# A change to a kernel

A Trainium2 kernel in raw Bass. Each change is traced through the code before it is run; then its result is given, and at the end why.

## The inputs

From the reference program:

~~~python
kernel_name = 'mk_conv_seq_d2_conv_nchw512_579db4'
~~~

The reference program's inputs, by name, type and shape:

~~~text
x: float32 [8, 512, 128, 128]
L0_conv_w_down: float32 [256, 2, 3, 3]
L0_conv_w_conv: float32 [8, 2]
L0_conv_w_up: float32 [512]
L1_conv_w_guide: float32 [128, 512]
L1_conv_w_fuse: float32 [512, 128]
L1_conv_bn_gamma: float32 [512]
L1_conv_bn_beta: float32 [512]
L1_conv_bn_mean: float32 [512]
L1_conv_bn_var: float32 [512]
~~~

## The kernel

This version passes the check below. Parts that the changes do not touch are left out, as marked.

~~~python
from contextlib import ExitStack
import concourse.bass as bass
import numpy as np
from concourse import mybir
F32 = mybir.dt.float32
BF16 = mybir.dt.bfloat16
ALU = mybir.AluOpType
ACT = mybir.ActivationFunctionType
AX = mybir.AxisListType
ds = bass.ds
P = 128
B, CH, H, W = 8, 512, 128, 128
HC, WC = H // 2, W // 2
PX = HC * WC
TILES = CH // 2 // P
XR = 16
CR = XR // 2
S = H // XR
SLOTS = 3
U = S // 2
STEPS = TILES * S
CN = CR * WC
K, N = 8, 2
KM_ITERS, EM_ITERS = 10, 10
EPS, BN_EPS = 1e-6, 1e-5
CHUNKS = PX // P
FEAT = 2 * K + 1
TAPS = [(ky, kx) for ky in (1, 2) for kx in (1, 0, 2)] + [(0, kx) for kx in (1, 0, 2)]
TAPS_DVE = [(1, 2), (2, 1), (2, 2), (0, 1)]
G = P // 2
LINES = XR + 2
C_ID, C_U, C_FIRST, C_LAST = 0, 128, 256, 384
C_SEED, C_TRI, C_IOTA, C_PREF = 512, 528, 592, 600
C_FY = 608
C_SEL = C_FY + S * LINES
C_MC = C_SEL + G
C_MF = C_MC + 8
C_ALL = C_MF + 2 * K
UP = (2 * HC) / (HC - 0.5)
PS_CONV, PS_T, PS_UP, PS_GRAM, PS_SMALL = 0, 1, 3, 4, 7
SM_SUM, SM_BLK, SM_Y1, SM_Y2 = 256, 296, 320, 328
GROUPS = 4
GC = CHUNKS // GROUPS
def shape_constants():
    def coords(n_in, n_out):
        at = np.linspace(0.0, n_in - 1.0, n_out).astype(np.float32)
        low = np.floor(at).astype(np.int64)
        return low, np.minimum(low + 1, n_in - 1), (at - low.astype(np.float32)).astype(np.float32)
# ... lines 49 to 57 left out
    for y in range(H):
        s, r = divmod(y, XR)
        low = CR * s + (r + 1) // 2 - 1
        upper = {int(y0[y]) - 1: np.float32(1), int(y0[y]): fy[y]}
        assert low in upper or (int(y0[y]) == low + 1 and not fy[y])
        c[:, C_FY + LINES * s + r + 1] = upper.get(low, 1)
    c[0, C_FIRST:C_FIRST + P] = 1
# ... lines 65 to 74 left out
def build(nc, x, w_down, w_conv, w_up, w_guide, w_guide_x, w_fuse, bn, consts, out):
    with ExitStack() as ctx:
        def sb(name, shape, dt=F32):
            return ctx.enter_context(nc.sbuf_tensor(name, shape, dt))
        def sem(name):
            return ctx.enter_context(nc.semaphore(name))
# ... lines 81 to 86 left out
        above = sb("above", [P, WC])
        taps = sb("taps", [P, 2 * TILES, len(TAPS), G])
        junk = sb("junk", [P, XR * W], BF16)
        cst = sb("cst", [P, C_ALL])
# ... lines 91 to 112 left out
        member = sb("member", [P, TILES, K])
        member_n = sb("member_n", [P, TILES, K])
        cnt = sb("cnt", [P, 3, K])
        c2 = sb("c2", [P, 2, K])
# ... lines 117 to 157 left out
        ps = ctx.enter_context(nc.psum_tensor("ps", [P, 8, 512], F32))
# ... lines 159 to 190 left out
        km_dve = sem("km_dve")
        km_pe = sem("km_pe")
        km_done = sem("km_done")
        v_ps = sem("v_ps")
        em_stat = sem("em_stat")
        em_stat_ps = sem("em_stat_ps")
        em_var = sem("em_var")
        em_logs = sem("em_logs")
        em_mix = sem("em_mix")
        em_coef = sem("em_coef")
        em_logp = sem("em_logp")
        em_exp = sem("em_exp")
        em_resp = sem("em_resp")
        em_blk = sem("em_blk")
        em_part = sem("em_part")
        em_sum = sem("em_sum")
        fin_dve = sem("fin_dve")
        fin_act = sem("fin_act")
        fin_pe = sem("fin_pe")
        params = sem("params")
        TABLE_DMAS, SETUP_DMAS = 2, 6
        xv = x.rearrange("b (t c i) (s r) w -> b t c i s (r w)", t=TILES, i=2, r=XR)
        xn = x.rearrange("b (t i c) (s r) w -> b t c i s (r w)", t=TILES, i=2, r=XR)
        ov = out.rearrange("b (t c i) (s r) w -> b t c i s (r w)", t=TILES, i=2, r=XR)
        def dram(view, b, t, s):
            return view[ds(b, 1), t, :, :, ds(s, 1), :].rearrange("a c i s f -> c (a i) (s f)")
        def dram_channel(view, b, t, s, i):
            return view[ds(b, 1), t, :, i, ds(s, 1), :].rearrange("a c s f -> c (a s f)")
        def stages(eng, stage_body):
            stage_body(0, 0, True, False, False)
            stage_body(1, 1, True, True, False)
            with eng.Fori(1, B // 2) as jj:
                for p in range(2):
                    stage_body(2 * jj + p, p, True, True, True)
            stage_body(B, 0, False, True, True)
            stage_body(B + 1, 1, False, False, True)
        def runs(em, eng, body, written_out=False, last_apart=False):
            if written_out:
                for t in range(TILES):
                    for u in range(U):
                        e = 2 * (U * t + u) - 2
                        phase = "none" if not em else "start" if e < 0 else \
                            "iterate" if e < EM_ITERS else "finish"
                        body(t, u, phase, e if phase == "iterate" else 0)
                return
            end = U - 1 if last_apart else U
            if not em:
                for t in range(TILES):
                    with eng.Fori(0, end) as u:
                        body(t, u, "none", 0)
                    for u in range(end, U):
                        body(t, u, "none", 0)
                return
            body(0, 0, "start", 0)
            with eng.Fori(1, end) as u:
                body(0, u, "iterate", 2 * u - 2)
            for u in range(end, U):
                body(0, u, "iterate", 2 * u - 2)
            with eng.Fori(0, 2) as u:
                body(1, u, "iterate", 2 * u + 2 * (U - 1))
            for u in range(2, U):
                body(1, u, "finish", 0)
        free_from_start = {"tensor": [*tp, *up_ps], "scalar": [*tc, conv_taken, conv_taken],
                           "vector": up_taken}
        def wait_all(eng, *waits):
            waits = [(s_, v if isinstance(v, int) else eng.snap(v)) for s_, v in waits
                     if not (isinstance(v, int) and v == 0)]
            for s_, v in waits:
                eng.wait_ge(s_, v)
            eng.sem_inc(passed)
        def diagonals(eng, t):
            sel = cst[:, C_SEL:C_SEL + G]
            for kt in range(2 * t, 2 * t + 2):
                for n, (ky, kx) in enumerate(TAPS):
                    k = 3 * ky + kx
                    if eng is nc.scalar:
                        eng.activation(taps[:, kt, n, :], sel, ACT.Copy, scale=wd[:, kt, k:k + 1])
                    else:
                        eng.tensor_scalar(taps[:, kt, n, :], sel, wd[:, kt, k:k + 1], None, ALU.mult)
            eng.drain().then_inc(taps_ready[t], 1)
        EARLY = 3
        def made_early(j, t, u, h):
            return isinstance(j, int) and j == 1 and t == 0 and 2 * u + h < EARLY
        def load(eng, b, t, s, h):
            eng.dma_start(xin[:, h, :, 1:XR + 1, :].rearrange("c i r w -> c i (r w)"),
                          dram(xn, b, t, s)).then_inc(x_in[h], 16)
        FULL = STEPS * (B - 2)
        def residual(o, i):
            n = o - FULL
            if n < 0:
                q, use = o % SLOTS, o // SLOTS
            else:
                q, use = n % (SLOTS + 2), n // (SLOTS + 2)
                if q >= SLOTS:
                    h = q - SLOTS
                    return xin[:, h, i, 1:, :], spare_in[h][i], 16 * use + 16, spare_stored[h][i]
                use += FULL // SLOTS
            return xres[:, q, i, :, :], xres_in[q][i], 16 * use + 16, stored[q][i]
        def conv_sum(do_out, h):
            return ps[:, PS_CONV if do_out or h == 0 else PS_UP, :].rearrange("c (r w) -> c r w", w=WC)
        def tap_input(h, i, ky, kx):
            rows = slice(ky, ky + XR - 1, 2)
            return xin[:, h, i, rows, 1:W - 2:2] if kx == 0 else xin[:, h, i, rows, kx - 1:W:2]
        def tap_part(h, i):
            return xres[:, h, i, 0:CN // W, :].rearrange("c r w -> c (r w)")
        block = ctx.enter_context(nc.Block())
        @block.sync
        def _(sp):
            sp.dma_start(cst[:, :], consts).then_inc(tables_in, 16)
            sp.dma_start(wd[:, :, :], w_down).then_inc(tables_in, 16)
            load(sp, 0, 0, 0, 0)
            load(sp, 0, 0, 1, 1)
            for tile, src in ((wc[:, :, :].rearrange("c k n -> c (k n)"), w_conv), (wu[:, :, :], w_up),
                              (wg[:, :, :], w_guide), (wgx[:, :, :], w_guide_x), (wf[:, :, :], w_fuse), (bnp[:, :, :], bn)):
                sp.dma_start(tile, src).then_inc(setup_in, 16)
            def reload(o):
                for i in range(2):
                    tile, landed, count, freed = residual(o, i)
                    if count > 16:
                        sp.wait_ge(freed, count - 16)
                    sp.dma_start(tile.rearrange("c r w -> c (r w)"),
                                 dram_channel(xv, o // STEPS, o % STEPS // S, o % S, i)).then_inc(landed, 16)
            def store(o):
                for i in range(2):
                    tile, landed, count, freed = residual(o, i)
                    sp.wait_ge(result[i], o + 1)
                    sp.dma_start(dram_channel(ov, o // STEPS, o % STEPS // S, o % S, i),
                                 tile.rearrange("c r w -> c (r w)")).then_inc(freed, 16)
            END = B * STEPS
            sp.wait_ge(km_done, 1)
            for o in range(SLOTS):
                reload(o)
            for o in range(END):
                if o == FULL:
                    sp.wait_ge(conv_ps, B * STEPS)
                    sp.wait_ge(xsummed, B * STEPS)
                    sp.wait_ge(halo, B * STEPS)
                    reload(o + SLOTS)
                    reload(o + SLOTS + 1)
                store(o)
                ahead = SLOTS - 1 if o <= FULL else SLOTS + 1
                if o > 0 and o + ahead < END:
                    reload(o + ahead)
            for o in range(END - SLOTS - 2, END):
                for i in range(2):
                    tile, landed, count, freed = residual(o, i)
                    sp.wait_ge(freed, count)
        @block.gpsimd
        def _(pool):
            pool.memset(ones[:, :], 1.0)
            pool.memset(lterm[:, :, K:K + 1], 0.0)
            for p in range(2):
                pool.memset(conv[:, p, TILES * PX:], 0.0)
            pool.drain().then_inc(pads_ready, 1)
            def halo_row(g, h, prev_count):
                wait_all(pool,
                         (conv_ps, g - 1),
                         (x_in[1 - h], prev_count))
                pool.tensor_copy(xin[:, h, :, 0, :], xin[:, 1 - h, :, XR, :]).then_inc(halo, 1)
            def halo_zero(g):
                if not (isinstance(g, int) and g == 0):
                    wait_all(pool,
                             (conv_ps, g - 1))
                pool.memset(xin[:, 0, :, 0, :], 0.0).then_inc(halo, 1)
            def em_coefficients(e, mix):
                pool.wait_ge(em_mix, mix + 1)
                pool.tensor_tensor(coef[:, :, 0:K], mu[:, :, 0:K], ivar[:, :, :], ALU.mult)
                pool.tensor_scalar(coef[:, :, K:2 * K], ivar[:, :, :], -0.5, None, ALU.mult)
                pool.tensor_tensor(lterm[:, :, 0:K], mu2[:, :, :], ivar[:, :, :], ALU.mult)
                pool.drain()
                pool.tensor_tensor(cdiff[:, :], coef[:, 1, :], coef[:, 0, :], ALU.subtract)
                pool.drain().then_inc(em_coef, 1)
            def stage_body(j, p, do_conv, do_em, do_out):
                def halo_of(t, u, h, top):
                    g = STEPS * j + S * t + 2 * u + h
                    landed = 8 * (STEPS * j + S * t) + 16 * u
                    if top and h == 0:
                        halo_zero(g)
                    else:
                        halo_row(g, h, landed + 16 * h)
                def sums_taken(n):
                    return EM_ITERS * (j - 1) + n if do_em else EM_ITERS * B
                def upsample_rows(t, u, h, top, sums):
                    o = STEPS * (j - 2) + S * t + 2 * u + h
# ... lines 375 to 377 left out
                    part_ = cst[:, ds(C_FY + LINES * (2 * u + h), LINES)].rearrange("c (k v) -> c k v", v=2)
                    if top and h == 0:
                        pool.memset(above[:, :], 0.0)
                        pool.drain()
# ... lines 382 to 394 left out
                def round_(t, u, top, em=None):
                    for h in range(2):
                        if do_out:
                            before = EM_ITERS if t == 1 else 0
                            upsample_rows(t, u, h, top, sums_taken(em + h if em is not None else before))
                        if do_conv:
                            halo_of(t, u, h, top)
                        if em is not None:
                            em_coefficients(EM_ITERS * (j - 1) + em + h, (EM_ITERS + 1) * (j - 1) + em + h)
                if do_out:
                    wait_all(pool, (conv_done, STEPS * (j - 1)))
                if not do_em:
                    for t in range(TILES):
                        round_(t, 0, True)
                        with pool.Fori(1, U) as u:
                            round_(t, u, False)
                    return
                round_(0, 0, True)
                with pool.Fori(1, U) as u:
                    round_(0, u, False, 2 * u - 2)
                round_(1, 0, True, 2 * (U - 1))
                round_(1, 1, False, 2 * U)
                for u in range(2, U):
                    round_(1, u, False)
            stage_body(0, 0, True, False, False)
            stage_body(1, 1, True, True, False)
            with pool.Fori(1, B // 2) as jj:
                for p in range(2):
                    stage_body(2 * jj + p, p, True, True, True)
            stage_body(B, 0, False, True, True)
            stage_body(B + 1, 1, False, False, True)
        @block.scalar
        def _(act):
            for free in free_from_start["scalar"]:
# ... lines 429 to 431 left out
            def k_means():
                def copy_round(q):
                    for h in range(2):
                        act.wait_ge(km_t[h], q + 1)
                        if not (isinstance(q, int) and q == 0):
                            act.wait_ge(km_g[h], q)
                        act.activation(xnormT[:, h, :], ps[:, PS_T + h, 0:TILES * P], ACT.Copy) \
                            .then_inc(km_c[h], 1)
                copy_round(0)
                with act.Fori(1, CHUNKS // 2) as q:
                    copy_round(q)
            def stage_body(j, p, do_conv, do_em, do_out):
                def step(t, u, h, phase, em, nxt):
                    g = STEPS * j + S * t + 2 * u + h
                    o = g - 2 * STEPS
                    if do_out:
                        act.wait_ge(up_ps[1], o + 1)
                        for i in range(2):
                            act.wait_ge(tp[i], o + 2)
                            act.activation(pairs[:, 4 * i:4 * i + 4, :].rearrange("c r w -> c (r w)"),
                                           ps[:, PS_T + i, :], ACT.Copy).then_inc(tc[i], 1)
                    if phase == "iterate":
                        e = EM_ITERS * (j - 1) + em + h
# ... lines 455 to 463 left out
                    if phase == "iterate":
                        act.wait_ge(em_logp, e + 1)
                        for n in range(N):
                            r = act.activation(resp[:, n, :], logp[:, n, :], ACT.Exp,
                                               scale=-1.0 if n == 0 else 1.0)
                        r.then_inc(em_exp, 1)
                    if phase == "finish" and (u, h) == (2, 0):
                        act.wait_ge(fin_dve, 3 * (j - 1) + 1)
                        act.activation(small[:, 3, :], small[:, 2, :], ACT.Exp, scale=-1.0) \
                            .then_inc(fin_act, 1)
                    if do_out:
                        for i in range(2):
                            tile, landed, count, freed = residual(o, i)
# ... lines 477 to 480 left out
                    if do_conv:
                        if do_out:
                            act.wait_ge(staged, o + 1)
                        act.wait_ge(conv_ps, g + 1)
                        if not do_em:
                            load_next(g, h, nxt)
                        act.activation(conv[:, p, ds(t * PX + CN * (2 * u + h), CN)],
                                       conv_sum(do_out, h).rearrange("c r w -> c (r w)"), ACT.Copy,
                                       accum_out=csum[:, p, t, ds(2 * u + h, 1)])
                        act.drain().then_inc(conv_taken, 1)
# ... lines 491 to 493 left out
                def load_next(g, h, nxt):
                    if nxt is not None:
                        nb, nt, nu = nxt
                        act.wait_ge(halo, g + 2)
                        load(act, j + nb, nt, 2 * nu + h, h)
                def following(t, u):
                    if isinstance(u, int) and u == U - 1:
                        if t + 1 < TILES:
                            return 0, t + 1, 0
                        return None if isinstance(j, int) and j == B - 1 else (1, 0, 0)
                    return 0, t, u + 1
                def round_(t, u, phase, em):
                    for h in range(2):
                        step(t, u, h, phase, em, following(t, u))
                if do_out:
                    act.wait_ge(params, j - 1)
                runs(do_em, act, round_, do_out, True)
            stage_body(0, 0, True, False, False)
            act.wait_ge(bn_var, 1)
            act.activation(inv_std[:, :], inv_std[:, :], ACT.Sqrt).then_inc(bn_root, 1)
            act.preload_act_table_set("natural_log_exp_and_others")
            k_means()
            stage_body(1, 1, True, True, False)
            for j in range(2, B):
                stage_body(j, j % 2, True, True, True)
            stage_body(B, 0, False, True, True)
            stage_body(B + 1, 1, False, False, True)
        @block.tensor
        def _(pe):
            for free in free_from_start["tensor"]:
                pe.sem_inc(free)
            def conv_taps(j, t, u, h, do_out, first=0, last=len(TAPS)):
                g = STEPS * j + S * t + 2 * u + h
                o = g - 2 * STEPS
                if first == 0:
                    pe.wait_ge(x_in[h], 8 * (STEPS * j + S * t) + 16 * u + 16)
                    pe.wait_ge(conv_taken, g + 2 if do_out else g + 1)
                acc = conv_sum(do_out, h)
                shared = isinstance(j, int) and j == 0
                if isinstance(j, int) and j == 0:
                    pe.wait_ge(taps_ready[t], 1)
                for n in range(first, last):
                    ky, kx = TAPS[n]
                    if ky == 0 and TAPS[n - 1][0] != 0:
                        pe.wait_ge(halo, g + 1)
                    if shared and (ky, kx) in TAPS_DVE:
                        continue
                    for i in range(2):
                        half = acc[G * i:G * (i + 1)]
                        mm = pe.matmul(half[:, :, 1:] if kx == 0 else half, taps[:, 2 * t + i, n, :],
                                       tap_input(h, i, ky, kx), start=n == 0, stop=n == len(TAPS) - 1 and not shared)
                if shared:
                    pe.wait_ge(dve_taps, g + 1)
                    for i in range(2):
                        mm = pe.matmul(acc[G * i:G * (i + 1)].rearrange("c r w -> c (r w)"), cst[:, C_SEL:C_SEL + G],
                                       tap_part(h, i), start=False, stop=True)
                if last == len(TAPS):
                    mm.then_inc(conv_ps, 1)
            def means(bank, p, weights, blocks):
                per = CN // P
                for c in range(per * blocks[0], per * blocks[1]):
                    for t in range(TILES):
                        m = pe.matmul(ps[:, bank, c * K:(c + 1) * K],
                                      conv[:, p, t * PX + c * P:t * PX + (c + 1) * P],
                                      weights[:, t, :], start=t == 0, stop=t == TILES - 1)
                return m
            def k_means():
                def turn(q, h, first=False):
                    pe.wait_ge(km_x, 2 * q + h + 1)
                    if not first:
                        pe.wait_ge(km_c[h], q)
                    for t in range(TILES):
                        m = pe.transpose(ps[:, PS_T + h, t * P:(t + 1) * P], xnorm[:, h, t, :], ident)
                    m.then_inc(km_t[h], 1)
                def gram_product(q, h, first=False, last=False):
                    pe.wait_ge(km_c[h], q + 1)
                    for a in range(TILES):
                        m = pe.matmul(ps[:, PS_GRAM + a, a * P:TILES * P], xnormT[:, h, a * P:(a + 1) * P],
                                      xnormT[:, h, a * P:], start=first, stop=last)
                    m.then_inc(km_g[h], 1)
                ROUNDS = CHUNKS // 2
                turn(0, 0, first=True)
                turn(0, 1, first=True)
                gram_product(0, 0, first=True)
                turn(1, 0)
                gram_product(0, 1)
                with pe.Fori(1, ROUNDS - 1) as q:
                    turn(q, 1)
                    gram_product(q, 0)
                    turn(q + 1, 0)
                    gram_product(q, 1)
                turn(ROUNDS - 1, 1)
                gram_product(ROUNDS - 1, 0)
                gram_product(ROUNDS - 1, 1, last=True)
                pe.wait_ge(km_up, 1)
                pe.transpose(ps[:, PS_GRAM + 2, 0:P], gram[:, 0, P:2 * P], ident).then_inc(km_low, 1)
                def over_channels(bank, col, weights, values):
                    for t in range(TILES):
                        m = pe.matmul(ps[:, bank, col:col + K], weights(t), values[:, t, :],
                                      start=t == 0, stop=t == TILES - 1)
                    return m
                def all_ones(t):
                    return ones[:, :]
                def early_taps(it):
                    done, goal = (len(TAPS) * EARLY * n // (KM_ITERS + 1) for n in (it, it + 1))
                    while done < goal:
                        step, first = divmod(done, len(TAPS))
                        last = min(len(TAPS), first + goal - done)
                        conv_taps(1, 0, step // 2, step % 2, False, first, last)
                        done += last - first
                for it in range(KM_ITERS + 1):
                    pe.wait_ge(km_dve, 2 * it + 1)
                    for a in range(TILES):
                        m = over_channels(PS_SMALL, K * a, lambda t: gram[:, t, a * P:(a + 1) * P], member)
                    m.then_inc(km_pe, 1)
                    over_channels(PS_T + 1, 0, all_ones, member).then_inc(km_pe, 1)
                    pe.wait_ge(km_dve, 2 * it + 2)
                    over_channels(PS_T, 0, all_ones, kt).then_inc(km_pe, 1)
                    early_taps(it)
                n = 2 * (KM_ITERS + 1)
                pe.wait_ge(km_dve, n + 1)
                over_channels(PS_SMALL, 0, all_ones, member).then_inc(km_pe, 1)
                pe.wait_ge(km_dve, n + 2)
                means(PS_T + 1, 0, member_n, (0, S)).then_inc(km_pe, 1)
                for i in range(2):
                    pe.wait_ge(km_dve, n + 3 + i)
                    pe.matmul(ps[:, PS_SMALL, 0:K], ones[:, :], part[:, 0, 0:K], start=True, stop=True) \
                        .then_inc(km_pe, 1)
            def next_means(j, p, u, h):
                block = 2 * u + h - 1
                if (u, h) == (0, 1):
                    pe.wait_ge(km_done, 1)
                if u < 2:
                    pe.wait_ge(em_var, (EM_ITERS + 1) * (j - 1) + 2 * (U + u) - 2 + h + 1)
                elif (u, h) == (2, 0):
                    pe.wait_ge(fin_dve, 3 * (j - 1) + 1)
                elif (u, h) == (3, 0):
                    pe.wait_ge(fin_dve, 3 * (j - 1) + 3)
                elif (u, h) == (3, 1):
                    pe.wait_ge(params, j)
                pe.wait_ge(conv_done, STEPS * j + S + block + 1)
                means(PS_SMALL, p, mean_w, (block, block + 1))
            def mixture_mean(b):
                pe.wait_ge(em_stat, 2 * b + 1)
                pe.matmul(ps[:, PS_SMALL, SM_SUM:SM_SUM + K], ones[:, :], part[:, 0, 0:K],
                          start=True, stop=True).then_inc(em_stat_ps, 1)
            def mixture_start(b):
                pe.wait_ge(em_stat, 2 * b + 2)
                for n, (weights, values) in enumerate((
                        (cst[:, C_FIRST:C_FIRST + P], feat[:, 0, 0:K]),
                        (cst[:, C_LAST:C_LAST + P], feat[:, CHUNKS - 1, 0:K]),
                        (ones[:, :], part[:, 0, 0:K]))):
                    m = pe.matmul(ps[:, PS_SMALL, SM_SUM + n * K:SM_SUM + (n + 1) * K], weights, values,
                                  start=True, stop=True)
                m.then_inc(em_stat_ps, 1)
            def excite_in(b):
                pe.wait_ge(fin_dve, 3 * b + 2)
                for part_, weights in enumerate((wgx, wg)):
                    for n in range(2 * TILES):
                        m = pe.matmul(ps[:, PS_SMALL, SM_Y1:SM_Y1 + 1], weights[:, n, :],
                                      chmean[:, part_, n:n + 1],
                                      start=part_ == n == 0, stop=part_ == 1 and n == 2 * TILES - 1)
                m.then_inc(fin_pe, 1)
            def excite_out(b):
                pe.wait_ge(fin_dve, 3 * b + 3)
                for n in range(2 * TILES):
                    m = pe.matmul(ps[:, PS_SMALL, SM_Y2 + n:SM_Y2 + n + 1], wf[:, n, :],
                                  squeeze[:, :], start=True, stop=True)
                m.then_inc(fin_pe, 1)
            def stage_body(j, p, do_conv, do_em, do_out):
                def step(t, u, h, phase, em):
                    g = STEPS * j + S * t + 2 * u + h
                    o = g - 2 * STEPS
                    if do_out:
                        pe.wait_ge(staged, o + 1)
                        for i in range(2):
                            pe.wait_ge(tc[i], o + 1)
                            for m in range(4):
                                k = CR * i + 2 * m + 1
                                mm = pe.transpose(ps[:, PS_T + i, m * P:(m + 1) * P],
                                                  lines[:, 0, k:k + 2, :].rearrange("c r w -> c (r w)"), ident)
                            mm.then_inc(tp[i], 1)
                    if phase == "start" and h == 1:
                        mixture_mean(j - 1)
                    def block_sums():
                        if do_conv and t == 1 and (u, h) != (0, 0):
                            next_means(j, p, u, h)
                        pe.wait_ge(em_resp, EM_ITERS * (j - 1) + em + h + 1)
                        for q in range(GROUPS):
                            m = pe.matmul(ps[:, PS_SMALL, SM_BLK:SM_BLK + N * GC]
                                          .rearrange("p (n c) -> p n c", n=N),
                                          feat[:, GC * q:GC * (q + 1), :].rearrange("p c f -> p (c f)"),
                                          resp[:, :, GC * q:GC * (q + 1)],
                                          start=q == 0, stop=q == GROUPS - 1)
                        m.then_inc(em_blk, 1)
                    if do_conv and not made_early(j, t, u, h):
                        conv_taps(j, t, u, h, do_out)
                    if phase == "start":
                        if h == 0:
                            if not (isinstance(j, int) and j == 1):
                                pe.wait_ge(conv_done, STEPS * j)
                                means(PS_SMALL, 1 - p, mean_w, (S - 1, S)).then_inc(v_ps, 1)
                        else:
                            mixture_start(j - 1)
                    if phase == "finish":
                        if do_conv:
                            next_means(j, p, u, h)
                        if (u, h) == (2, 1):
                            excite_in(j - 1)
                        elif (u, h) == (3, 0):
                            excite_out(j - 1)
                    def mixture_sums():
                        e = EM_ITERS * (j - 1) + em + h
                        pe.wait_ge(em_part, e + 1)
                        pe.matmul(ps[:, PS_SMALL, SM_SUM:SM_SUM + N * FEAT], ones[:, :],
                                  part[:, :, :].rearrange("c n k -> c (n k)"),
                                  start=True, stop=True).then_inc(em_sum, 1)
                    if phase == "iterate":
                        block_sums()
                        mixture_sums()
                    if do_out:
                        for half in range(2):
                            pe.wait_ge(tc[half], o + 2)
                            pe.wait_ge(up_taken[half], o + 1)
                            for m in range(4):
                                for odd, at in enumerate((slice(0, WC), slice(WC, P))):
                                    mm = pe.matmul(ps[:, PS_UP + 2 * half + odd, m * W:(m + 1) * W],
                                                   pairs[at, 4 * half + m, :], cst[at, C_U:C_U + W],
                                                   start=True, stop=True)
                            mm.then_inc(up_ps[half], 1)
                def round_(t, u, phase, em):
                    for h in range(2):
                        step(t, u, h, phase, em)
                runs(do_em, pe, round_, do_em)
            stage_body(0, 0, True, False, False)
            pe.wait_ge(pads_ready, 1)
            k_means()
            stage_body(1, 1, True, True, False)
            with pe.Fori(1, B // 2) as jj:
                for p in range(2):
                    stage_body(2 * jj + p, p, True, True, True)
            stage_body(B, 0, False, True, True)
            stage_body(B + 1, 1, False, False, True)
        @block.vector
        def _(dve):
            def tt(out_, a, b, op):
                dve.tensor_tensor(out_, a, b, op)
                return dve.drain()
            def tsc(out_, a, s1, s2, op0, op1=ALU.bypass):
                dve.tensor_scalar(out_, a, s1, s2, op0, op1) if s2 is not None else \
                    dve.tensor_scalar(out_, a, s1, None, op0)
                return dve.drain()
            def stt(out_, a, s, b, op0, op1):
                dve.scalar_tensor_tensor(out_, a, s, b, op0, op1)
                return dve.drain()
            def red(out_, a, op=ALU.add):
                dve.tensor_reduce(out_, a, AX.X, op)
                return dve.drain()
            def recip(out_, a):
                dve.reciprocal(out_, a)
                return dve.drain()
            for free in free_from_start["vector"]:
                dve.sem_inc(free)
            dve.wait_ge(tables_in, 16 * TABLE_DMAS)
            diagonals(dve, 0)
            f_ck = feat[:, :, :]
            f_kc = feat[:, :, :].rearrange("p c k -> p k c")
            def shared_taps(t, s):
                h = s % 2
                g = S * t + s
                dve.wait_ge(x_in[h], 8 * (S * t + s - h) + 16)
                if g >= 2:
                    dve.wait_ge(conv_ps, g - 1)
                for n, (ky, kx) in enumerate(TAPS_DVE):
                    if ky == 0:
                        dve.wait_ge(halo, g + 1)
                    for i in range(2):
# ... lines 771 to 773 left out
                        if n == 0:
                            dve.tensor_scalar(part_, tap_input(h, i, ky, kx), wd[:, kt, k:k + 1], None, ALU.mult)
                        else:
                            dve.scalar_tensor_tensor(part_, tap_input(h, i, ky, kx), wd[:, kt, k:k + 1], part_,
                                                     ALU.mult, ALU.add)
                    d = dve.drain()
                d.then_inc(dve_taps, 1)
            def step_range(g):
                t, s = divmod(g, S)
                dve.wait_ge(conv_done, g + 1)
                rows = conv[:, 0, t * PX + CN * s:t * PX + CN * (s + 1)]
                dve.tensor_reduce(lo_step[:, t, s:s + 1], rows, AX.X, ALU.min)
                dve.tensor_reduce(hi_step[:, t, s:s + 1], rows, AX.X, ALU.max)
            def k_means():
# ... lines 788 to 792 left out
                def normalise(q):
                    for h in range(2):
                        if not (isinstance(q, int) and q == 0):
                            dve.wait_ge(km_t[h], q)
                        for t in range(TILES):
                            m = dve.tensor_scalar(xnorm[:, h, t, :],
                                                  conv[:, 0, ds(t * PX + P * (2 * q + h), P)],
                                                  lo[:, t:t + 1], hi[:, t:t + 1], ALU.subtract, ALU.mult)
                        m.then_inc(km_x, 1)
# ... lines 802 to 818 left out
                def wide(v, shape=(P, TILES, K)):
                    return v.unsqueeze(1 if v.shape[1] == K else 2).to_broadcast(list(shape))
                prefer = cst[:, C_PREF:C_PREF + K]
                dve.tensor_copy(point_sq[:, :, :], wide(sq[:, :]))
                dve.drain()
                def flat_(t_):
                    return t_[:, :, :].rearrange("c t k -> c (t k)")
                with dve.Fori(0, KM_ITERS + 1) as it:
                    dve.wait_ge(km_pe, 3 * it + 1)
                    products = ps[:, PS_SMALL, 0:TILES * K]
                    count = ps[:, PS_T + 1, 0:K]
                    tt(flat_(kt), products, flat_(member), ALU.mult).then_inc(km_dve, 1)
                    dve.wait_ge(km_pe, 3 * it + 2)
                    dve.tensor_scalar(cnt[:, 0, :], count, 1.0, None, ALU.max)
                    tsc(cnt[:, 2, :], count, 0.0, None, ALU.is_le)
# ... lines 834 to 840 left out
                    stt(flat_(dist), flat_(dots), -2.0, flat_(point_sq), ALU.mult, ALU.add)
                    dve.wait_ge(km_pe, 3 * it + 3)
                    tt(c2[:, 1, :], ps[:, PS_T, 0:K], cnt[:, 0, :], ALU.mult)
                    tt(c2[:, 0, :], c2[:, 0, :], c2[:, 1, :], ALU.add)
                    tt(dist[:, :, :], dist[:, :, :], wide(c2[:, 0, :]), ALU.add)
# ... lines 846 to 849 left out
                    tt(member[:, :, :], dist[:, :, :], wide(kbest[:, :]), ALU.is_equal) \
                        .then_inc(km_dve, 1)
                n = 3 * (KM_ITERS + 1)
                dve.wait_ge(km_pe, n + 1)
                tsc(cnt[:, 0, :], ps[:, PS_SMALL, 0:K], 1.0, None, ALU.max)
                recip(cnt[:, 1, :], cnt[:, 0, :])
                tt(member_n[:, :, :], member[:, :, :], wide(cnt[:, 1, :]), ALU.mult).then_inc(km_dve, 1)
                dve.wait_ge(km_pe, n + 2)
                got = ps[:, PS_T + 1, 0:CHUNKS * K].rearrange("p (c k) -> p c k", k=K)
                dve.tensor_copy(kpx[:, :, :], got)
                dve.tensor_reduce(part[:, 0, 0:K], got.rearrange("p c k -> p k c"), AX.X, ALU.add)
                dve.drain().then_inc(km_dve, 1)
                dve.wait_ge(km_pe, n + 3)
                tsc(kv[:, :], ps[:, PS_SMALL, 0:K], 1.0 / PX, None, ALU.mult)
                dev = f_ck[:, :, 0:K]
                tt(dev, kpx[:, :, :], kv[:, :].unsqueeze(1).to_broadcast([P, CHUNKS, K]), ALU.subtract)
                tt(dev, dev, dev, ALU.mult)
                red(part[:, 0, 0:K], f_kc[:, 0:K, :]).then_inc(km_dve, 1)
                dve.wait_ge(km_pe, n + 4)
                dve.tensor_copy(kv[:, :], ps[:, PS_SMALL, 0:K])
                dve.drain()
# ... lines 871 to 880 left out
                tt(sorted_member[:, :, :], wide(kbest[:, :]), wide(cst[:, C_IOTA:C_IOTA + K]), ALU.is_equal)
                red(kbest[:, :], member_n[:, :, :])
                tt(mean_w[:, :, :], sorted_member[:, :, :], wide(kbest[:, :]), ALU.mult).then_inc(km_done, 1)
            def mixture_mean(b):
                if isinstance(b, int) and b == 0:
                    perm, terms = klt[:, :, :], lines[:, :, :, :].rearrange("p q r w -> p (q r w)")[:, 0:CHUNKS * K * K] \
                        .rearrange("p (c k m) -> p c k m", k=K, m=K)
# ... lines 888 to 892 left out
                    got = f_ck[:, :, 0:K]
                else:
                    dve.wait_ge(v_ps, b)
                    got = ps[:, PS_SMALL, 0:CHUNKS * K].rearrange("p (c k) -> p c k", k=K)
# ... lines 897 to 899 left out
            def mixture_variance():
                tsc(dmean[:, :], ps[:, PS_SMALL, SM_SUM:SM_SUM + K], 1.0 / PX, None, ALU.mult)
                d = f_ck[:, :, 0:K]
                tt(d, d, dmean[:, :].unsqueeze(1).to_broadcast([P, CHUNKS, K]), ALU.subtract)
                tt(f_ck[:, :, K:2 * K], d, d, ALU.mult)
                red(part[:, 0, 0:K], f_kc[:, K:2 * K, :]).then_inc(em_stat, 1)
            def mixture_start():
                dve.tensor_copy(mu[:, :, 0:K], ps[:, PS_SMALL, SM_SUM:SM_SUM + N * K]
                                .rearrange("p (n k) -> p n k", n=N))
                for n in range(N):
                    dve.tensor_scalar(varw[:, n, 0:K], ps[:, PS_SMALL, SM_SUM + N * K:SM_SUM + (N + 1) * K],
                                      1.0 / PX, EPS, ALU.mult, ALU.add)
                    dve.memset(varw[:, n, K:K + 1], 1.0 / N)
                dve.drain()
                tt(mu2[:, :, :], mu[:, :, 0:K], mu[:, :, 0:K], ALU.mult).then_inc(em_var, 1)
                recip(ivar[:, :, :], varw[:, :, 0:K]).then_inc(em_mix, 1)
            def em_update(e):
                dve.wait_ge(em_sum, e + 1)
                sums = ps[:, PS_SMALL, SM_SUM:SM_SUM + N * FEAT].rearrange("p (n k) -> p n k", n=N)
                dve.tensor_scalar(varw[:, :, K], sums[:, :, 2 * K], 1.0 / PX, None, ALU.mult)
                recip(rn[:, :], sums[:, :, 2 * K])
                tt(mu[:, :, :], sums[:, :, 0:2 * K], rn[:, :].unsqueeze(2).to_broadcast([P, N, 2 * K]),
                   ALU.mult)
                tt(mu2[:, :, :], mu[:, :, 0:K], mu[:, :, 0:K], ALU.mult)
                tt(varw[:, :, 0:K], mu[:, :, K:2 * K], mu2[:, :, :], ALU.subtract)
                tsc(varw[:, :, 0:K], varw[:, :, 0:K], EPS, EPS, ALU.add, ALU.max).then_inc(em_var, 1)
                recip(ivar[:, :, :], varw[:, :, 0:K]).then_inc(em_mix, 1)
# ... lines 927 to 940 left out
            def em_responsibilities(e):
                dve.wait_ge(em_exp, e + 1)
                tt(esum[:, :], resp[:, 0, :], resp[:, 1, :], ALU.add)
                recip(esum[:, :], esum[:, :])
                tt(resp[:, :, :], resp[:, :, :], esum[:, :].unsqueeze(1).to_broadcast([P, N, CHUNKS]),
                   ALU.mult)
                dve.drain().then_inc(em_resp, 1)
                dve.tensor_reduce(part[:, :, 2 * K], resp[:, :, :], AX.X, ALU.add)
            def em_parts(e):
                dve.wait_ge(em_blk, e + 1)
                tt(blk[:, :, :], ps[:, PS_SMALL, SM_BLK:SM_BLK + N * GC].rearrange("p (n c) -> p n c", n=N),
                   cst[:, C_MC:C_MC + GC].unsqueeze(1).to_broadcast([P, N, GC]), ALU.mult)
                red(bsum[:, :], blk[:, :, :])
                tt(part[:, :, 0:2 * K], cst[:, C_MF:C_MF + 2 * K].unsqueeze(1).to_broadcast([P, N, 2 * K]),
                   bsum[:, :].unsqueeze(2).to_broadcast([P, N, 2 * K]), ALU.mult).then_inc(em_part, 1)
            def conv_edges(q):
                rows = conv[:, q, 0:TILES * PX].rearrange("c (t h w) -> c t h w", t=TILES, w=WC)
                cols = conv[:, q, 0:TILES * PX].rearrange("c (t h w) -> c t w h", t=TILES, w=WC)
                dve.tensor_reduce(cedge[:, 0, :], rows[:, :, 0:HC:HC - 1, :], AX.XY, ALU.add)
                dve.tensor_reduce(cedge[:, 1, :], cols[:, :, 0:WC:WC - 1, :], AX.XY, ALU.add)
                dve.tensor_reduce(cedge[:, 2, :], rows[:, :, 0:HC:HC - 1, 0:WC:WC - 1], AX.XY, ALU.add)
                dve.drain()
                tt(cedge[:, 0, :], cedge[:, 0, :], cedge[:, 1, :], ALU.add)
                stt(cedge[:, 0, :], cedge[:, 2, :], -0.25, cedge[:, 0, :], ALU.mult, ALU.add)
            def order_components():
# ... lines 966 to 969 left out
                tsc(gt_, le, -1.0, 1.0, ALU.mult, ALU.add)
                for n, first, second in ((0, le, gt_), (1, gt_, le)):
                    dve.tensor_tensor(s0, first, mu[:, 0, 0:K], ALU.mult)
                    tt(s1, second, mu[:, 1, 0:K], ALU.mult)
                    tt(s0, s0, s1, ALU.add)
                    if n == 0:
                        tt(z, s0, wc[:, :, n], ALU.mult)
                    else:
                        tt(s0, s0, wc[:, :, n], ALU.mult)
                        tt(z, z, s0, ALU.add).then_inc(fin_dve, 1)
# ... lines 980 to 997 left out
            def excite(q):
                y = small[:, 6, 0:2 * TILES]
                tt(y, ps[:, PS_SMALL, SM_Y2:SM_Y2 + 2 * TILES], bnp[:, 2, :], ALU.subtract)
                tt(y, y, inv_std[:, :], ALU.mult)
                tt(y, y, bnp[:, 0, :], ALU.mult)
                tt(y, y, bnp[:, 1, :], ALU.add)
                tsc(shift[:, q, :], y, 0.0, 6.0, ALU.max, ALU.min).then_inc(params, 1)
            def before_taps(b, q, u, h, phase, em, held):
                if phase != "iterate":
                    held()
                if phase == "start" and h == 1:
                    dve.wait_ge(em_stat_ps, 2 * b + 1)
                    mixture_variance()
                elif phase == "finish" and (u, h) == (2, 0):
                    order_components()
                    conv_edges(q)
# ... lines 1014 to 1018 left out
            def after_taps(b, q, u, h, phase, em):
                if phase == "start":
                    if h == 0:
                        mixture_mean(b)
                    else:
                        dve.wait_ge(em_stat_ps, 2 * b + 2)
                        mixture_start()
# ... lines 1026 to 1036 left out
                elif phase == "iterate":
                    em_update(EM_ITERS * b + em + h)
            def stage_body(j, p, do_conv, do_em, do_out):
                def step(t, u, h, phase, em):
                    g = STEPS * j + S * t + 2 * u + h
                    o = g - 2 * STEPS
                    hold = isinstance(j, int) and j == B
                    def held():
                        if hold and o > FULL:
                            t0, n0 = divmod(o - 1 - FULL, S)
                            output_update(o - 1, t0, 1)
                    if do_em:
                        before_taps(j - 1, 1 - p, u, h, phase, em, held)
                        after_taps(j - 1, 1 - p, u, h, phase, em)
                    if do_out:
                        output_update(o, t, 0)
                        if not hold or o == FULL + STEPS - 1:
# ... lines 1054 to 1067 left out
                def round_(t, u, phase, em):
                    for h in range(2):
                        step(t, u, h, phase, em)
                runs(do_em, dve, round_, do_out)
            for t in range(TILES):
                for s in range(S):
# ... lines 1074 to 1083 left out
            recip(inv_std[:, :], inv_std[:, :])
            stage_body(1, 1, True, True, False)
            for j in range(2, B):
                stage_body(j, j % 2, True, True, True)
            stage_body(B, 0, False, True, True)
            stage_body(B + 1, 1, False, False, True)
def kernel(x, L0_conv_w_down, L0_conv_w_conv, L0_conv_w_up, L1_conv_w_guide, L1_conv_w_fuse,
           L1_conv_bn_gamma, L1_conv_bn_beta, L1_conv_bn_mean, L1_conv_bn_var):
    import concourse.bacc as bacc
    from concourse.bass_utils import run_bass_kernel_spmd
    def by_channel(v):
        v = np.asarray(v)
        v = v.reshape(TILES, P, 2, *v.shape[1:])
        return np.ascontiguousarray(np.moveaxis(v, 0, 1).reshape(P, TILES * 2, *v.shape[3:]))
# ... lines 1098 to 1107 left out
    arrays = {k: np.ascontiguousarray(v) for k, v in arrays.items()}
    nc = bacc.Bacc("TRN2", target_bir_lowering=False, num_devices=1)
    args = [nc.dram_tensor(k, v.shape, mybir.dt.from_np(v.dtype), kind="ExternalInput").ap()
            for k, v in arrays.items()]
    args.append(nc.dram_tensor("out", (B, CH, H, W), F32, kind="ExternalOutput").ap())
# ... lines 1113 to 1116 left out
~~~

## The check

Each version is built for the chip and then run in the instruction-level simulator with its race detector on. The run must end, and the outputs must be finite and agree with the reference within bounds. A version can fail by a data race, a semaphore race, a deadlock, NaN or inf, wrong values, a read of memory that it has not written, or a refusal by the build. The simulator fills memory that was never written with NaN and refuses most reads of bytes that still belong to an earlier tile. The race detector takes semaphore waits and drains, with what follows from them, as order. Queue order serves between TensorE's matmuls and transposes, except in the row-tile case below; on another engine it does not order a compute instruction's write after an earlier compute instruction's read, whatever the distance. It also counts as data races, when nothing orders them, two engines on one PSUM bank and 32-partition quadrant, reads included; two matmuls from different row tiles of one tiling mode into one bank and quadrant; and two Pool instructions in which different Q7 cores both read or both write the same 16 partitions, the cores being counted from each operand's start partition. A wait on an engine's compute instruction covers its earlier compute instructions. Most reads of SBUF or PSUM bytes last written under another tensor's name are refused, padding included.

## Change 1, to the kernel above

~~~diff
--- before.py
+++ after.py
@@ -269,6 +269,7 @@
                         eng.tensor_scalar(taps[:, kt, n, :], sel, wd[:, kt, k:k + 1], None, ALU.mult)
             eng.drain().then_inc(taps_ready[t], 1)
         EARLY = 3
+        EARLY_TAPS = 6
         def made_early(j, t, u, h):
             return isinstance(j, int) and j == 1 and t == 0 and 2 * u + h < EARLY
         def load(eng, b, t, s, h):
@@ -614,7 +615,13 @@
                 pe.wait_ge(km_dve, n + 1)
                 over_channels(PS_SMALL, 0, all_ones, member).then_inc(km_pe, 1)
                 pe.wait_ge(km_dve, n + 2)
-                means(PS_T + 1, 0, member_n, (0, S)).then_inc(km_pe, 1)
+                step = EARLY
+                for block in range(S):
+                    m = means(PS_T + 1, 0, member_n, (block, block + 1))
+                    if block == S - 1:
+                        m.then_inc(km_pe, 1)
+                    first, last = (EARLY_TAPS * x // S for x in (block, block + 1))
+                    conv_taps(1, 0, step // 2, step % 2, False, first, last)
                 for i in range(2):
                     pe.wait_ge(km_dve, n + 3 + i)
                     pe.matmul(ps[:, PS_SMALL, 0:K], ones[:, :], part[:, 0, 0:K], start=True, stop=True) \
@@ -687,7 +694,8 @@
                                           start=q == 0, stop=q == GROUPS - 1)
                         m.then_inc(em_blk, 1)
                     if do_conv and not made_early(j, t, u, h):
-                        conv_taps(j, t, u, h, do_out)
+                        begun = isinstance(j, int) and j == 1 and t == 0 and 2 * u + h == EARLY
+                        conv_taps(j, t, u, h, do_out, EARLY_TAPS if begun else 0)
                     if phase == "start":
                         if h == 0:
                             if not (isinstance(j, int) and j == 1):
~~~

### Trace

1. The hunks in order.
 - Hunk 1 adds the constant `EARLY_TAPS = 6`.
 - Hunk 2 replaces one `means(PS_T + 1, 0, member_n, (0, S))` by eight one-block calls into bank 2. The `km_pe` increment sits on the last, and each call is followed by a slice of `conv_taps(1, 0, 1, 1, ...)`. It touches `xin[:, 1]`, `taps`, `x_in[1]`, `conv_taken` and a PSUM bank.
 - Hunk 3 starts that same step in stage 1 at tap 6 instead of tap 0.

2. Numbers: S=8, U=4, STEPS=16, nine taps. `step = EARLY` gives u=1, h=1, so g=19. `conv_sum(False, 1)` is bank `PS_UP`=3, with halves on partitions 0–63 and 64–127.

3. The slices `EARLY_TAPS * x // S` for x=0..8 are 0,0,1,2,3,3,4,5,6.
 - Block 0 gives (0,0), block 1 (0,1), block 2 (1,2), block 4 (3,3), block 7 (5,6). Taps 0 to 5 are each issued once.
 - Could an empty slice use an unbound `mm`? `mm.then_inc` needs `last == len(TAPS)`, and `shared` is false for j=1, so no.
 - Blocks 0 and 1 both run the `first == 0` waits, and a repeated wait is harmless.
 - The new locals `step`, `block`, `first` and `last` in `k_means` disturb no nested function; `early_taps` binds its own.

4. Can the wait `conv_taken >= g + 1` = 20 be met during k-means?
 - `free_from_start` supplies 2, stage 0 supplies 16, so ACT must finish g=16 and g=17.
 - `early_taps` reaches goal 27 at `it`=10, so steps 16, 17 and 18 are complete and `conv_ps` is 19 before this code.
 - ACT has ended its own k-means and enters `body(0, 0, "start", 0)`, which covers exactly g=16 and g=17. The printed mixture waits there are under `"iterate"`, which begins at g=18. Both copies can run, giving 20.

5. Can `x_in[1] >= 8*16 + 16 + 16` = 160 be met?
 - That load is step 3 of image 1, issued by ACT at g=17 through `load_next`, which waits `halo >= 19`. The call for a stage with `do_em` falls in left-out lines and cannot be placed exactly.
 - Halo 19 is row g=18. Pool reaches it in the first trip of its loop, before that trip's `em_coefficients`; `halo_row` wants `conv_ps >= 17` and `x_in[1] >= 144`.
 - Early step 18 already needs halo 19 for its top taps. No cycle appears.

6. Would a top-row tap hang? Halo 20 for g=19 follows `em_coefficients(0, 0)` on Pool, which waits on `em_mix`, made only after k-means. Requesting it here would block for ever. But `TAPS[6]` is the first with ky=0, and the slices end at 6, so that wait is not issued early. It runs in stage 1, after `mixture_mean`, `mixture_start` and the sums of g=18.

7. Is bank 3 untouched while its sum stays open?
 - k-means products use banks 7, 2 and 1; the Gram work used 4 to 6; `mixture_mean`, `mixture_start` and `block_sums` use 7. The upsampling matmuls reach bank 3 only under `do_out`.
 - ACT's read of bank 3 for g=17 ends before `act.drain().then_inc(conv_taken, 1)`, which PE waits for.
 - The Trainium skill's PSUM page states that a first-matmul flag clears bits only in its own bank and written quadrants. The start flags in bank 2 therefore leave bank 3's partial sums alone, and the two halves occupy different quadrants. Resuming at n=6 has `start` false, so it adds.

8. Does DVE read bank 2 too soon, or against PE? The increment is on block 7's last matmul; the TensorE page of the Trainium skill gives matmul completion in program order, so all 32 chunks are written. The trailing tap 5 writes bank 3 while DVE reads bank 2: no shared bank.

9. Is `xin[:, 1]` stable from tap 0 to tap 8?
 - Taps with ky=1 read rows 1,3..15 and ky=2 rows 2,4..16; Pool's halo for g=19 writes row 0 only.
 - Pool's halo for g=20 reads row 16, a read against reads.
 - The next load into that half follows ACT's g=19, which waits `conv_ps >= 20`, incremented only after tap 8.

10. Does stage 1 pick the right step? PE's `runs(do_em, pe, round_, do_em)` is written out, so u is an integer: `made_early` skips 16–18, `begun` holds only for 19. Skipped `x_in` and `conv_taken` waits were taken earlier on the same queue. Operands keep their legal forms, with full 128-row contraction.

11. No failing access is found. The riskiest is the open sum in bank 3 together with its early waits. It is covered by `conv_taken` reaching 20 in ACT's start round and by stopping before `TAPS[6]`. The remaining doubt is in ACT's left-out lines. The forecast is a pass.

Verdict before the run: it passes the check (chance of passing: 88 in 100).

### Result

The version passed the check.

## Why change 1 passed

A near version deadlocked:

~~~text
DeadlockException: Deadlock detected!
simulate(): machine quiescent with 46 timeline(s) still parked — deadlock:
  core 0 I-10302: parked on SemWait { wait: SyncWait { sync_type: semaphore, id: 159, ant_name: Some("km_pe"), wait_mode: sem_ge_imm, wait_value: Some(35), wait_reg: None }, receive_overhead_ns: 7 }
  core 0 I-1185: parked on SemWait { wait: SyncWait { sync_type: semaphore, id: 166, ant_name: Some("em_mix"), wait_mode: sem_ge_reg, wait_value: None, wait_reg: Some("Pool_tmp_1182") }, receive_overhead_ns: 35 }
[cut]
~~~

From that version to this one:

~~~diff
--- before.py
+++ after.py
@@ -269,6 +269,6 @@
                         eng.tensor_scalar(taps[:, kt, n, :], sel, wd[:, kt, k:k + 1], None, ALU.mult)
             eng.drain().then_inc(taps_ready[t], 1)
-        EARLY = 4
-        EARLY_IN_ITERATIONS = 3
+        EARLY = 3
+        EARLY_TAPS = 6
         def made_early(j, t, u, h):
             return isinstance(j, int) and j == 1 and t == 0 and 2 * u + h < EARLY
@@ -597,5 +597,5 @@
                     return ones[:, :]
                 def early_taps(it):
-                    done, goal = (len(TAPS) * EARLY_IN_ITERATIONS * n // (KM_ITERS + 1) for n in (it, it + 1))
+                    done, goal = (len(TAPS) * EARLY * n // (KM_ITERS + 1) for n in (it, it + 1))
                     while done < goal:
                         step, first = divmod(done, len(TAPS))
@@ -616,10 +616,10 @@
                 over_channels(PS_SMALL, 0, all_ones, member).then_inc(km_pe, 1)
                 pe.wait_ge(km_dve, n + 2)
-                step = EARLY_IN_ITERATIONS
+                step = EARLY
                 for block in range(S):
                     m = means(PS_T + 1, 0, member_n, (block, block + 1))
                     if block == S - 1:
                         m.then_inc(km_pe, 1)
-                    first, last = (len(TAPS) * x // S for x in (block, block + 1))
+                    first, last = (EARLY_TAPS * x // S for x in (block, block + 1))
                     conv_taps(1, 0, step // 2, step % 2, False, first, last)
                 for i in range(2):
@@ -695,5 +695,6 @@
                         m.then_inc(em_blk, 1)
                     if do_conv and not made_early(j, t, u, h):
-                        conv_taps(j, t, u, h, do_out)
+                        begun = isinstance(j, int) and j == 1 and t == 0 and 2 * u + h == EARLY
+                        conv_taps(j, t, u, h, do_out, EARLY_TAPS if begun else 0)
                     if phase == "start":
                         if h == 0:
~~~

The easiest place to break was the top-row taps of g=19. `conv_taps` waits `halo` >= 20 before `TAPS[6]`, the first with ky=0. Pool makes halo 20 only after `em_coefficients(0, 0)`, which waits `em_mix` >= 1, and `mixture_start` gives that only after k-means.

In the near version the slices were `len(TAPS) * x // S`: 0, 1, 2, 3, 4, 5, 6, 7, 9. Block 6 therefore issued tap 6, and PE waited for halo 20 before block 7's `means`, which carries `km_pe` number 35 (33 from the rounds, then 34, then 35). The message shows a wait on `km_pe` for 35, likely DVE's, and one on `em_mix` with Pool's register. The cycle is PE on halo, Pool on `em_mix`, DVE on `km_pe`, PE. PE's own parked wait is not in the printed part, so it is likely.

Here `EARLY_TAPS * x // S` ends at 6, so only taps 0 to 5 run early. `conv_taps(j, t, u, h, do_out, EARLY_TAPS if begun else 0)` takes taps 6 to 8 in stage 1, after `mixture_start`. The deciding rule is in the code: PE's queue must not wait for what follows its own later increment. The sum in bank 3 stays open safely, since flags clear bits per bank and quadrant (the Trainium skill's PSUM page).

The trace in hindsight. Step 6 decided it: the halo wait for g=19 "would block for ever" inside k-means, and the near version's run bears this out. Recounting gives 20 for `conv_taken` (2 + 16 + 2), 160 for `x_in[1]` and slices ending at 6, as steps 3 to 5 say. Step 5 left the place of ACT's `load_next` open, and step 9's claim that the next load follows ACT's wait rests on the same left-out lines. The pass settles both for this simulated run; no run on a chip is shown.

To carry over. When matmuls with waits are moved ahead of an increment on the same in-order queue, follow each wait they bring to its producer and check that the producer does not need that increment; here, check at which tap the `halo` wait starts.
